# A change to a kernel

A Trainium2 kernel in raw Bass. Each change is traced through the code before it is run; then its result is given, and at the end why.

## The inputs

From the reference program:

~~~python
kernel_name = 'mk_metaformer_d1_conv_nhwc512_r4_652646'
~~~

The reference program's inputs, by name, type and shape:

~~~text
x: float32 [1, 32, 128, 128]
L0_conv_z2: float32 [1, 32, 128, 128]
L0_conv_z3: float32 [1, 32, 128, 128]
L0_conv_ln1_w: float32 [32]
L0_conv_ln1_b: float32 [32]
L0_conv_ln2_w: float32 [32]
L0_conv_ln2_b: float32 [32]
L0_conv_ln3_w: float32 [32]
L0_conv_ln3_b: float32 [32]
L0_conv_ln5_w: float32 [32]
L0_conv_ln5_b: float32 [32]
L0_conv_l1_w: float32 [32, 32]
L0_conv_l1_b: float32 [32]
L0_conv_l2_w: float32 [32, 32]
L0_conv_l2_b: float32 [32]
L0_conv_l3_w: float32 [32, 32]
L0_conv_l3_b: float32 [32]
L0_conv_l4_w: float32 [32, 32]
L0_conv_l4_b: float32 [32]
L0_conv_l5_w: float32 [32, 32]
L0_conv_l5_b: float32 [32]
L0_conv_g1_w: float32 [32, 32]
L0_conv_g1_b: float32 [32]
L0_conv_g2_w: float32 [32, 32]
L0_conv_g2_b: float32 [32]
L0_conv_g3_w: float32 [32, 32]
L0_conv_g3_b: float32 [32]
L0_conv_g4_w: float32 [32, 32]
L0_conv_g4_b: float32 [32]
L0_conv_g5_w: float32 [32, 32]
L0_conv_g5_b: float32 [32]
L0_ffn_W_g: float32 [128, 8]
L0_ffn_w1: float32 [8, 128, 512]
L0_ffn_b1: float32 [8, 512]
L0_ffn_w2: float32 [8, 512, 128]
L0_ffn_b2: float32 [8, 128]
~~~

## The kernel

This version passes the check below. Parts that the changes do not touch are left out, as marked.

~~~python
from contextlib import ExitStack
import concourse.bass as bass
from concourse import mybir
ALU = mybir.AluOpType
ACT = mybir.ActivationFunctionType
F32 = mybir.dt.float32
BF16 = mybir.dt.bfloat16
I32 = mybir.dt.int32
AX = mybir.AxisListType
P = 128
C = 32
Q = P // C
# ... lines 13 to 17 left out
E_ = 8
# ... lines 19 to 30 stand in the diff
        def sb(name, shape, dt=F32):
            return ctx.enter_context(nc.sbuf_tensor(name, shape, dt))
# ... lines 33 to 39 stand in the diff
        ZB = sb("ZB", [P, C, P])
        ZD = sb("ZD", [P, P, C])
        p2T = sb("p2T", [P, C, P])
        p3T = sb("p3T", [P, C, P])
        z12, z13 = Z2, Z3
        R = sb("R", [P, SLOTS, Q, C])
        RS = sb("RS", [P, SLOTS, Q, C])
# ... lines 47 to 52 left out
        ZDf = ZD[:].rearrange("p a b -> p (a b)")
# ... lines 54 to 58 left out
        ident = sb("ident", [P, P])
# ... lines 60 to 68 left out
        st = sb("st", [P, 8, C])
# ... lines 70 to 73 left out
        Zt = ZB[:].rearrange("p a b -> p (a b)").rearrange("p (j c) -> p j c", c=C)
# ... lines 75 to 84 stand in the diff
        BIASES = [(5, 7, 6, 0), (7, 9, 6, 256), (9, 10, 7, 0), (4, 5, 7, 128), (0, 4, 5, 0)]
        NORM = [1, 2, 3, 0, 0]
        w1s = Z2.rearrange("p c j -> p (c j)")
        w2s = Z3.rearrange("p c j -> p (c j)")
# ... lines 89 to 145 stand in the diff
            "cenz sqz varz lnz rnz zn z_one z_plus "
            "pr2 sg2 gate2 pr3 sg3 gate3 "
            "xbn xst xrs z1 z1a z1_bias amu acen asq avar ars anorm "
            "t1 t1c t1d pra sga gata g5mm g5s tz tzc tzd ein einc "
# ... lines 150 to 156 stand in the diff
            act.wait_ge(s[done], before + 1)
            act.activation(out, out, ACT.Exp, scale=-0.5).then_inc(s[done], 1)
        def z1(eng, a, b, signal):
            eng.wait_ge(s["xrs"], 2)
            for c in range(a, b):
                eng.tensor_scalar(ZA[:, c, :], X[:, c, :], st[:, 2, c:c + 1], st[:, 6, c:c + 1],
# ... lines 163 to 182 left out
            pool.tensor_tensor(xs, xs, sig5[:, 16 * n:16 * n + 16, :], ALU.add).then_inc(s["x2"], 1)
        def row_stats(dve, eps, tag, base):
            me, mo, ve, vo = bn[:, :, 1], bn[:, :, 4], bn[:, :, 2], bn[:, :, 5]
            dve.tensor_tensor(st[:, 0, :], me, mo, ALU.add).then_inc(s[tag], 1)
            dve.tensor_tensor(st[:, 1, :], me, mo, ALU.subtract).then_inc(s[tag], 1)
            dve.tensor_tensor(st[:, 3, :], ve, vo, ALU.add).then_inc(s[tag], 1)
            dve.wait_ge(s[tag], base + 3)
            dve.tensor_scalar(st[:, 2, :], st[:, 0, :], 0.5, None, ALU.mult)
            dve.scalar_tensor_tensor(st[:, 4, :], st[:, 1, :], 0.25, st[:, 1, :], ALU.mult, ALU.mult)\
                .then_inc(s[tag], 1)
# ... lines 193 to 224 stand in the diff
        def logits(pe, h):
            pe.wait_ge(s["txlc"], 4 * h + 4)
            for g in range(4):
                c = 16 * h + 4 * g
                mm = pe.matmul(bank[6 + h][32 * g:32 * g + 32, :], wg_cen[:],
                               XT[:, c:c + 4, :].rearrange("p c i -> p (c i)"), start=True, stop=True)
            mm.then_inc(s["lgt"], 1)
        def logits_turned(pe, h):
            pe.wait_ge(s["lgc"], h + 1)
            for v in range(4):
                mm = pe.transpose(bank[1 + h][:, v * P:(v + 1) * P], lgT[:, h, v * P:(v + 1) * P], ident[:])
            mm.then_inc(s["lgx"], 1)
        @block.sync
        def _(sp):
# ... lines 239 to 248 left out
            sp.dma_start(X[:, :, :], x_v).then_inc(s["x_in"], 16)
            for q in range(Q):
                sp.dma_start(Z3[q * C:(q + 1) * C, :, :], z3[0, :, q * C:(q + 1) * C, :]).then_inc(s["z3_in"], 16)
            for q in range(Q):
                sp.dma_start(BD[q * C:(q + 1) * C, :, q, :], conv_b[0:NA, :].partition_broadcast(C))\
                    .then_inc(s["bd_in"], 16)
# ... lines 255 to 280 stand in the diff
            pool.wait_ge(s["ones_set"], 1)
            pool.affine_select(out=ident[:], in_=ident[:], compare_op=ALU.not_equal, fill=1.0, base=0,
                               pattern=[[-1, P]], channel_multiplier=1).then_inc(s["ones_set"], 1)
            pool.memset(onec[:], 1.0).then_inc(s["z_one"], 1)
            pool.memset(lower[:], 1.0).then_inc(s["cst"], 1)
            pool.wait_ge(s["cst"], 1)
            pool.affine_select(out=lower[:], in_=lower[:], compare_op=ALU.is_gt, fill=0.0, base=0,
                               pattern=[[1, P]], channel_multiplier=-1).then_inc(s["cst"], 1)
# ... lines 289 to 299 stand in the diff
            pool.tensor_tensor(bsum, bsum, bhi[:], ALU.subtract).then_inc(s["b_step"], 1)
# ... lines 301 to 303 left out
            pool.tensor_tensor(bsum, bsum, bmid[:], ALU.subtract).then_inc(s["b_step"], 1)
# ... lines 305 to 317 left out
            for k in range(NCH):
                d = slice(k * CH, (k + 1) * CH)
                pool.tensor_tensor(ZD[:, d, :], ZA[:, :, d].rearrange("p c j -> p j c"),
                                   rsd[:, d].unsqueeze(2).to_broadcast([P, CH, C]), ALU.mult).then_inc(s["anorm"], 1)
# ... lines 322 to 349 stand in the diff
                pe.wait_ge(s["z2a_in" if g < 4 else "z2b_in" if g < 8 else "z3_in"], 64)
# ... lines 351 to 375 left out
            def proj(z, tag, a, m, before):
# ... lines 377 to 385 left out
                for h in range(2):
                    mm = pe.matmul(o[:, 256 * h:256 * h + 256], z[:, 2 * m + h, :],
# ... lines 388 to 472 left out
            def proj5(n):
# ... lines 474 to 480 left out
                for v in range(4):
                    mm = pe.matmul(o[:, v * P:(v + 1) * P], T5[:, 4 * n + v, :], RS[:, 9].rearrange("p q c -> p (q c)"),
# ... lines 483 to 489 left out
            for n in range(8):
# ... lines 491 to 493 left out
                for v in range(4):
                    mm = pe.transpose(bank[4 + n % 2][:, v * P:(v + 1) * P], X[:, 4 * n + v, :], ident[:])
                mm.then_inc(s["txl"], 1)
# ... lines 497 to 499 left out
            logits_turned(pe, 0)
# ... lines 501 to 538 stand in the diff
            act.wait_ge(s["mh_set"], 7)
# ... lines 540 to 566 left out
            def t1_copy(n):
                act.wait_ge(s["t1"], n + 1)
                act.activation(ZB[:, 4 * n:4 * n + 4, :].rearrange("p a b -> p (a b)"), bank[n % 2][:, :], ACT.Copy,
                               bias=1.0)\
                    .then_inc(s["t1c"], 1)
            for m in range(16):
                sigma("2", m, 0)
                if m < (C - Z1_ACT) // 2:
                    act.wait_ge(s["z1_bias"], 1)
                    for c in range(Z1_ACT + 2 * m, Z1_ACT + 2 * m + 2):
                        act.activation(ZA[:, c, :], X[:, c, :], ACT.Identity, scale=st[:, 6, c:c + 1],
                                       bias=st[:, 4, c:c + 1]).then_inc(s["z1a"], 1)
# ... lines 579 to 638 left out
            for n in range(-2, 10):
                for stage, ahead in ((t5_copy, 2), (square5, 1), (rsqrt5, 0)):
                    if 0 <= n + ahead < 8:
                        stage(n + ahead)
                if 0 <= n - 2 < 8:
                    elu_exp(act, n - 2)
# ... lines 645 to 654 stand in the diff
                               ACT.Copy).then_inc(s["txlc"], 1)
                if n == 6:
# ... lines 657 to 689 stand in the diff
            dve.memset(wg_cen[:], 0.0).then_inc(s["wgz"], 1)
            dve.memset(BD[:], 0.0).then_inc(s["r_zero"], 1)
            dve.memset(pick3[:], 0.0).then_inc(s["mh_set"], 1)
# ... lines 693 to 699 stand in the diff
            for k in range(3):
                dve.memset(pick3[32 * k:32 * k + 1, :], 1.0).then_inc(s["mh_set"], 1)
            for q in range(Q):
                d = slice(q * C, (q + 1) * C)
                dve.memset(blk[d, d], 1.0 / C).then_inc(s["mh_set"], 1)
# ... lines 705 to 793 left out
                    dve.tensor_tensor(wg_cen[:, 0:E_], wg[:], bank[1][:, 0:E_], ALU.subtract).then_inc(s["wg_set"], 1)
# ... lines 795 to 833 left out
            dve.scalar_tensor_tensor(st[:, 4, :], st[:, 2, :], -1.0, st[:, 6, :], ALU.mult, ALU.mult)\
                .then_inc(s["xl_bias"], 1)
            done = [0]
            def step(ins):
                ins.then_inc(s["rt_"], 1)
# ... lines 839 to 966 stand in the diff
# ... lines 967 to 987 left out
~~~

## The check

Each version is built for the chip and then run in the instruction-level simulator with its race detector on. The run must end, and the outputs must be finite and agree with the reference within bounds. A version can fail by a data race, a semaphore race, a deadlock, NaN or inf, wrong values, a read of memory that it has not written, or a refusal by the build. The simulator fills memory that was never written with NaN and refuses most reads of bytes that still belong to an earlier tile.

## Change 1, to the kernel above

~~~diff
--- before.py
+++ after.py
@@ -19,12 +19,14 @@
 F = 512
 K_ = F // P
 TOP = 2
-BODY = 8
-TILES = TOP * C + E_ - 1
-BODIES = -(-TILES // BODY)
-ROWS_ = BODIES * BODY + 4
-AHEAD = 7
+HALF = C + E_ - 2
+TILES = 2 * HALF
 RING = 8
+SIDE = 8
+ROW = P + SIDE
+WIDE = P + ROW
+RS_, BIAS_, P_LO, P_HI, TO_B, TO_OUT = range(6)
+NOWHERE = 8000
 EPS_C, EPS = 1e-6, 1e-5
 def build(nc, x, z2, z3, conv_w, conv_b, ln_p, W_g, w1, b1, w2, b2, out):
     with ExitStack() as ctx:
@@ -33,7 +35,9 @@
         def sem(name):
             return ctx.enter_context(nc.semaphore(name))
         bank = [ctx.enter_context(nc.psum_tensor(f"bank{i}", [P, 512], F32)) for i in range(8)]
-        X = sb("X", [P, C, P])
+        XR = sb("XR", [P, C, ROW])
+        X = XR[:, :, SIDE:ROW]
+        XRi = XR[:].rearrange("p c w -> p (c w)").bitcast(I32).rearrange("p (c w) -> p c w", c=C)
         Z23 = sb("Z23", [P, 2, C, P])
         Z2, Z3 = Z23[:, 0], Z23[:, 1]
         ZA = sb("ZA", [P, C, P])
@@ -75,10 +79,8 @@
         T5 = p2T
         elu_b = p3T[:].rearrange("p a b -> p (a b)")[:, 0:2048].rearrange("p (k n f) -> p k n f", k=2, n=2)
         um, ue = elu_b[:, 0], elu_b[:, 1]
-        PARTS = [(0, 8), (8, 16), (16, 24), (24, 28), (28, 32)]
         Z1_ACT = 24
-        XL_ACT = 20
-        PIECES = 4
+        PIECES = 2
         NZ = 16
         cen_bank = [0, 1, 4, 5, 6, 7]
         proj_bank = [6, 7, 4, 5]
@@ -89,57 +91,55 @@
         b1r = sb("b1r", [E_ * K_, P])
         b1T = sb("b1T", [P, E_ * K_])
         b2s = sb("b2s", [P, E_ * P])
-        XL = ZB
         XT = p2T
-        BH = p3T[:].rearrange("p a b -> p (a b)").bitcast(BF16).rearrange("p (r n) -> p r n", n=TOP * C)
-        AW = sb("AW", [P, 2, TILES, TOP * C], BF16)
-        count_r = ZDf.bitcast(BF16).rearrange("p (r n) -> p r n", n=TOP * C)
+        BH = p3T[:].rearrange("p a b -> p (a b)").bitcast(BF16)[:, 0:P * C].rearrange("p (r n) -> p r n", n=C)
+        AW = sb("AW", [P, 2, HALF, C], BF16)
+        count_r = ZDf.bitcast(BF16)[:, 0:P * C].rearrange("p (r n) -> p r n", n=C)
         wg = sb("wg", [P, E_])
         wg_cen = sb("wg_cen", [P, 32])
         lgT = sb("lgT", [P, 2, 4 * P])
         mean_p = sb("mean_p", [P, P])
         ZAf = ZA[:].rearrange("p a b -> p (a b)")
-        rt = ZAf[:, 0:12 * C * E_].rearrange("p (k n) -> p k n", k=12)
-        te = ZAf[:, 12 * C * E_:12 * C * E_ + ROWS_ * E_].rearrange("p (t e) -> p t e", e=E_)
-        rs_ = sb("rs_", [P, 10, C])
-        re_ = sb("re_", [P, 8, E_])
-        prob = sb("prob", [P, TOP, C])
+        rt = ZAf.rearrange("p (k n) -> p k n", k=8)
+        te = ZB[:].rearrange("p a b -> p (a b)")[:, 0:TILES * E_].rearrange("p (t e) -> p t e", e=E_)
+        rs_ = sb("rs_", [P, 14, C])
+        pp = sb("pp", [P, 6, C])
+        re_ = sb("re_", [P, 10, TOP, E_])
+        ntile = sb("ntile", [P, 2, TOP * E_], I32)
         slot = sb("slot", [P, TOP, C])
-        sloti = sb("sloti", [P, 3, TOP * C], I32)
-        slota = sb("slota", [P, 2, TOP * C], BF16)
-        M_ = sb("M_", [P, C * E_], BF16)
+        sloti = sb("sloti", [P, 3, C], I32)
+        slota = sb("slota", [P, 2, C], BF16)
+        cnt = sb("cnt", [P, TOP * E_], BF16)
         lower = sb("lower", [P, P], BF16)
         ones = sb("ones", [P, P], BF16)
         iota_w = sb("iota_w", [P, P])
         iota_p = sb("iota_p", [P, 1])
-        spare = sb("spare", [P, TILES])
-        cnum = sb("cnum", [P, TOP * C], BF16)
+        cnum = sb("cnum", [P, C], BF16)
         w8 = sb("w8", [P, E_])
-        thr = sb("thr", [P, C])
-        zero256 = sb("zero256", [P, C * E_])
-        vt = sb("vt", [P, 6, TILES])
-        idx = sb("idx", [P, TOP, TILES], I32)
-        tef = sb("tef", [P, ROWS_])
-        tile_e = sb("tile_e", [P, ROWS_], I32)
-        gix = sb("gix", [P, RING, 1], I32)
-        six = sb("six", [P, RING, 1], I32)
+        zeros = sb("zeros", [P, TOP * C * E_])
+        vt = sb("vt", [P, 3, HALF])
+        idx = sb("idx", [P, HALF], I32)
+        tef = sb("tef", [P, TILES])
+        tile_e = sb("tile_e", [P, TILES], I32)
         XTf = XT[:].rearrange("p c i -> p (c i)")
-        xg = XTf[:, 0:1024].rearrange("p (n h) -> p n h", n=RING)
         xgT = sb("xgT", [P, 2, P])
+        yb = sb("yb", [P, 2, P])
         hs = XTf[:, 1024:2048].rearrange("p (n f) -> p n f", n=2)
         hg = XTf[:, 2048:3072].rearrange("p (n f) -> p n f", n=2)
         w1t = XTf[:, 3072:4096].rearrange("p (n f) -> p n f", n=2)
-        in_tile = XTf.bitcast(BF16)[:, 0:TILES * TOP * C].rearrange("p (t n) -> p t n", t=TILES)
-        ys = sb("ys", [P, RING, P])
-        Y1, Y2 = p2T, p3T
-        xrows = nc.dram_tensor("xrows", (C * P, P), F32)
-        yrows = nc.dram_tensor("yrows", ((TOP * C + TILES) * P, P), F32)
+        in_tile = XTf.bitcast(BF16)[:, 0:HALF * C].rearrange("p (t n) -> p t n", t=HALF)
+        ring = sb("ring", [P, RING, WIDE])
+        ringi = ring[:].rearrange("p n w -> p (n w)").bitcast(I32).rearrange("p (n w) -> p n w", n=RING)
+        blank = sb("blank", [P, WIDE])
+        blanki = blank[:].bitcast(I32)
+        xrows = nc.dram_tensor("xrows", (C * P + 1, ROW), F32)
+        brows = nc.dram_tensor("brows", (HALF * P, WIDE), F32)
         g_in = [sem(f"g_in{i}") for i in range(RING)]
-        y_in = [sem(f"y_in{i}") for i in range(10)]
+        b_in = [sem(f"b_in{i}") for i in range(RING)]
         sct = [sem(f"sct{i}") for i in range(RING)]
         s = {n: sem(n) for n in (
-            "w_in xr_out tbn tst trs wg_in wg_sum wg_set xlp xla xl_bias txl txlc wgz lgt lgc lgx rt_ rex wk rank vmm aw_set ve idx_set te_set cst b1_in b1_turned b1_set count_set "
-            "ftx fxc fw1 fm1 fad fge fm2 fy fsi fgi pool_go y_scaled y_sum fin").split()}
+            "w_in xr_out tbn tst trs wg_in wg_sum wg_set xl_bias txl txlc wgz lgt lgc lgx rt_ dd ds rex es ep2 pg p_set side_set blank_set blank_out wk rank vmm aw_set ve idx_set te_set cst b1_in b1_turned b1_set count_set "
+            "ftx fxn fxc fw1 fm1 fad fge fm2 fyb fy").split()}
         s |= {n: sem(n) for n in (
             "ones_set r_zero diag_in lnp_in braw_in bd_in x_in z2a_in z2b_in z3_in "
             "consts lnb_set bd_set bias_mm bsum_set b_step bb_set rs_set mh_set "
@@ -150,7 +150,7 @@
             "t5 t5c t5d cen5 sq5 var5 ln5 rn5 norm5 pr5 u5 um5 ue5 y5 x2 out_done").split()}
         block = ctx.enter_context(nc.Block())
         x_v = x.rearrange("a c i j -> i (a c) j")
-        out_v = out.rearrange("a c i j -> i (a c) j")
+        out_rows = out.rearrange("a c i j -> (a c i) j")
         def rsqrt(act, out, v, ready, count, done, before):
             act.wait_ge(s[ready], count)
             act.activation(out, v, ACT.Ln).then_inc(s[done], 1)
@@ -193,32 +193,25 @@
             dve.tensor_scalar(st[:, 7, :], st[:, 3, :], 1.0 / P, eps, ALU.mult, ALU.add).then_inc(s[tag], 1)
             dve.wait_ge(s[tag], base + 5)
             dve.tensor_tensor(st[:, 5, :], st[:, 7, :], st[:, 4, :], ALU.add).then_inc(s[tag], 1)
-        def past(eng, signal, r, n):
-            if not isinstance(r, int) or BODY * r + n > 0:
-                eng.wait_ge(signal, BODY * r + n)
-        expert_of = {}
-        def load_experts(eng, r, quad):
+        def past(eng, signal, n):
+            if n > 0:
+                eng.wait_ge(signal, n)
+        def load_experts(eng, expert_of, quad):
             _, vals = nc.values_load_multi_w_load_instructions(
-                tile_e[0:1, bass.ds(BODY * r + 4 * quad, 4)], engines=(eng.engine,), min_val=0, max_val=E_ - 1,
+                tile_e[0:1, 4 * quad:4 * quad + 4], engines=(eng.engine,), min_val=0, max_val=E_ - 1,
                 skip_runtime_bounds_check_because="the table's entries are a count of 0 to 8, cut at 7")
             for n, v in enumerate(vals):
                 expert_of[4 * quad + n] = v
-        def tiles(eng, experts, *stages):
-            def body(r, first):
-                for n in range(first, BODY if not isinstance(r, int) else min(BODY, TILES - BODY * r)):
-                    if experts and n == 0:
-                        load_experts(eng, r, 0)
-                    if experts and n >= 0 and n % 4 == 1:
-                        load_experts(eng, r, n // 4 + 1)
-                    for stage, ahead in stages:
-                        if not isinstance(r, int) or 0 <= BODY * r + n + ahead < TILES:
-                            stage(r, n + ahead)
-            if experts:
-                load_experts(eng, 0, 0)
-            body(0, -AHEAD)
-            with eng.Fori(1, BODIES - 1) as r:
-                body(r, 0)
-            body(BODIES - 1, 0)
+        def tiles(eng, expert_of, *stages):
+            load_experts(eng, expert_of, 0)
+            for t in range(-2, TILES):
+                if t >= 0 and t % 4 == 1 and t // 4 + 1 < TILES // 4:
+                    load_experts(eng, expert_of, t // 4 + 1)
+                for stage, ahead in stages:
+                    if 0 <= t + ahead < TILES:
+                        stage(t + ahead)
+        def reused(t):
+            return 16 * (t // RING)
         def busy_work(pe, n):
             for _ in range(n):
                 pe.matmul(bank[3][:, :], blk[:], RS[:, 0:4].rearrange("p s q c -> p (s q c)"), start=True, stop=True)
@@ -255,26 +248,28 @@
             sp.dma_start(b1r[:], b1.rearrange("e (k f) -> (e k) f", k=K_)).then_inc(s["b1_in"], 16)
             sp.dma_start(wg[:], W_g).then_inc(s["wg_in"], 16)
             sp.dma_start(b2s[:], b2.rearrange("e h -> (e h)").partition_broadcast(P)).then_inc(s["w_in"], 16)
+            sp.wait_ge(s["blank_set"], 3)
+            sp.dma_start(brows.ap().rearrange("(t p) w -> p t w", p=P),
+                         blank[:].unsqueeze(1).to_broadcast([P, HALF, WIDE])).then_inc(s["blank_out"], 16)
+            sp.dma_start(xrows.ap()[C * P:C * P + 1, :], blank[0:1, P:WIDE]).then_inc(s["blank_out"], 16)
             sp.wait_ge(s["ein"], 8)
             sp.dma_start(w1s.rearrange("p (e f) -> p e f", e=E_), w1.rearrange("e h f -> h e f")).then_inc(s["w_in"], 16)
             sp.dma_start(w2s.rearrange("p (e k h) -> p e k h", e=E_, h=P), w2.rearrange("e (k p) h -> p e k h", p=P))\
                 .then_inc(s["w_in"], 16)
-            xr = xrows.ap().rearrange("(c i) j -> i c j", i=P)
-            for n in range(4):
-                sp.wait_ge(s["xla"], min(8 * n + 8, XL_ACT))
-                if 8 * n + 8 > XL_ACT:
-                    sp.wait_ge(s["xlp"], 8 * n + 8 - XL_ACT)
-                sp.dma_start(xr[:, 8 * n:8 * n + 8, :], XL[:, 8 * n:8 * n + 8, :]).then_inc(s["xr_out"], 16)
+            sp.wait_ge(s["side_set"], 3)
+            sp.wait_ge(s["p_set"], 2)
+            sp.wait_ge(s["x2"], 8)
+            sp.dma_start(xrows.ap()[0:C * P, :].rearrange("(i c) w -> i (c w)", c=C),
+                         XR[:].rearrange("p c w -> p (c w)")).then_inc(s["xr_out"], 16)
+            for u in range(RING):
+                sp.wait_ge(sct[u], 16 * -(-(HALF - u) // RING))
+            for t in range(HALF, TILES):
+                if t >= HALF + RING:
+                    sp.wait_ge(sct[t % RING], reused(t))
+                sp.dma_start(ring[:, t % RING, :], brows.ap()[(t - HALF) * P:(t - HALF + 1) * P, :])\
+                    .then_inc(b_in[t % RING], 16)
             for u in range(RING):
                 sp.wait_ge(sct[u], 16 * -(-(TILES - u) // RING))
-            yr = yrows.ap()[0:TOP * C * P, :].rearrange("(k c i) j -> k i c j", k=TOP, i=P)
-            for n, (a, b) in enumerate(PARTS):
-                for k, Y in reversed(list(enumerate((Y1, Y2)))):
-                    sp.dma_start(Y[:, a:b, :], yr[k][:, a:b, :]).then_inc(y_in[2 * n + k], 16)
-            for n, (a, b) in enumerate(PARTS):
-                sp.wait_ge(s["fin"], n + 1)
-                sp.dma_start(out_v[:, a:b, :], X[:, a:b, :]).then_inc(s["out_done"], 16)
-            sp.wait_ge(s["out_done"], 16 * len(PARTS))
         @block.gpsimd
         def _(pool):
             pool.memset(ident[:], 0.0).then_inc(s["ones_set"], 1)
@@ -289,11 +284,15 @@
             imp = dict(allow_small_or_imprecise_dtypes=True)
             pool.iota(iota_w[:], pattern=[[1, P]], base=0, channel_multiplier=0, **imp).then_inc(s["cst"], 1)
             pool.iota(iota_p[:], pattern=[[0, 1]], base=0, channel_multiplier=1, **imp).then_inc(s["cst"], 1)
-            pool.iota(spare[:], pattern=[[P, TILES]], base=(TOP * C + 1) * P, channel_multiplier=1, **imp)\
-                .then_inc(s["cst"], 1)
-            pool.iota(cnum[:], pattern=[[1, TOP * C]], base=1, channel_multiplier=0, **imp).then_inc(s["cst"], 1)
+            pool.iota(cnum[:], pattern=[[1, C]], base=1, channel_multiplier=0, **imp).then_inc(s["cst"], 1)
             pool.iota(w8[:], pattern=[[-1, E_]], base=E_, channel_multiplier=0, **imp).then_inc(s["cst"], 1)
-            pool.iota(thr[:], pattern=[[P, C]], base=0, channel_multiplier=0, **imp).then_inc(s["cst"], 1)
+            pool.iota(XRi[:, :, TO_OUT], pattern=[[P, C]], base=0, channel_multiplier=1).then_inc(s["cst"], 1)
+            pool.memset(XR[:, :, TO_OUT + 1:SIDE], 0.0).then_inc(s["cst"], 1)
+            pool.memset(blank[:], 0.0).then_inc(s["blank_set"], 1)
+            pool.wait_ge(s["blank_set"], 1)
+            for k in (TO_B, TO_OUT):
+                pool.iota(blanki[:, P + k:P + k + 1], pattern=[[0, 1]], base=NOWHERE, channel_multiplier=0)\
+                    .then_inc(s["blank_set"], 1)
             pool.wait_ge(s["bsum_set"], 1)
             pool.tensor_copy(bhi[:], bsum).then_inc(s["b_step"], 1)
             pool.wait_ge(s["b_step"], 1)
@@ -322,28 +321,51 @@
             for n in range(7):
                 x_add(pool, n)
             pool.wait_ge(s["ein"], 8)
-            pool.iota(count_r, pattern=[[1, P], [0, TOP * C]], base=0, channel_multiplier=0, **imp)\
+            pool.iota(count_r, pattern=[[1, P], [0, C]], base=0, channel_multiplier=0, **imp)\
                 .then_inc(s["count_set"], 1)
             pool.wait_ge(s["trs"], 2)
-            for c in range(XL_ACT, C):
-                pool.tensor_scalar(XL[:, c, :], X[:, c, :], st[:, 2, c:c + 1], st[:, 6, c:c + 1],
-                                   ALU.subtract, ALU.mult).then_inc(s["xlp"], 1)
-            def gather(r, n):
-                pool.wait_ge(s["fgi"], BODY * r + n + 1)
-                past(pool, s["ftx"], r, n - RING + 1)
-                pool.sem_inc(s["pool_go"], 1)
-                pool.indirect_dma_start(out=xg[:, n % RING, :], out_offset=None, in_=xrows.ap(),
-                                        in_offset=bass.IndirectOffsetOnAxis(ap=gix[:, n % RING, :], axis=0))\
-                    .then_inc(g_in[n % RING], 16)
-            def scatter(r, n):
-                pool.wait_ge(s["fsi"], BODY * r + n + 1)
-                pool.wait_ge(s["fy"], BODY * r + n + 1)
-                pool.sem_inc(s["pool_go"], 1)
-                pool.indirect_dma_start(out=yrows.ap(), in_=ys[:, n % RING, :], in_offset=None,
-                                        out_offset=bass.IndirectOffsetOnAxis(ap=six[:, n % RING, :], axis=0))\
-                    .then_inc(sct[n % RING], 16)
-            pool.wait_ge(s["xr_out"], 64)
-            tiles(pool, False, (gather, AHEAD), (scatter, 0))
+            pool.tensor_copy(XR[:, :, RS_], st[:, 6, :]).then_inc(s["side_set"], 1)
+            pool.wait_ge(s["dd"], 2)
+            pool.tensor_tensor(rt[:, 5, 0:C * E_].rearrange("p (c e) -> p c e", e=E_),
+                               rt[:, 0, 0:C * E_].rearrange("p (c e) -> p c e", e=E_),
+                               st[:, 6, :].unsqueeze(2).to_broadcast([P, C, E_]), ALU.mult).then_inc(s["ds"], 1)
+            pool.wait_ge(s["xl_bias"], 1)
+            pool.tensor_copy(XR[:, :, BIAS_], st[:, 4, :]).then_inc(s["side_set"], 1)
+            pool.wait_ge(s["es"], 3)
+            pool.wait_ge(s["ep2"], 3)
+            p1, p2, first_lo, first_hi = rs_[:, 8, :], rs_[:, 9, :], rs_[:, 10, :], rs_[:, 11, :]
+            for k, (g, p) in enumerate(((first_lo, p1), (first_hi, p2), (first_hi, p1), (first_lo, p2))):
+                pool.tensor_tensor(pp[:, k, :], g, p, ALU.mult).then_inc(s["pg"], 1)
+            pool.wait_ge(s["pg"], 4)
+            pool.tensor_tensor(XR[:, :, P_LO], pp[:, 0, :], pp[:, 1, :], ALU.add).then_inc(s["p_set"], 1)
+            pool.tensor_tensor(XR[:, :, P_HI], pp[:, 2, :], pp[:, 3, :], ALU.add).then_inc(s["p_set"], 1)
+            def gather(t):
+                if t >= RING:
+                    pool.wait_ge(sct[t % RING], reused(t))
+                pool.indirect_dma_start(out=ring[:, t % RING, P:WIDE], out_offset=None, in_=xrows.ap(),
+                                        in_offset=bass.IndirectOffsetOnAxis(ap=idx[:, t:t + 1], axis=0))\
+                    .then_inc(g_in[t % RING], 16)
+            def scatter(t):
+                pool.wait_ge(s["fy"], t + 1)
+                if t < HALF:
+                    pool.indirect_dma_start(
+                        out=brows.ap(), in_=ring[:, t % RING, :], in_offset=None,
+                        out_offset=bass.IndirectOffsetOnAxis(ap=ringi[:, t % RING, P + TO_B:P + TO_B + 1], axis=0),
+                        bounds_check=HALF * P - 1, oob_is_err=False).then_inc(sct[t % RING], 16)
+                else:
+                    pool.indirect_dma_start(
+                        out=out_rows, in_=ring[:, t % RING, ROW:WIDE], in_offset=None,
+                        out_offset=bass.IndirectOffsetOnAxis(ap=ringi[:, t % RING, P + TO_OUT:P + TO_OUT + 1], axis=0),
+                        bounds_check=C * P - 1, oob_is_err=False).then_inc(sct[t % RING], 16)
+            pool.wait_ge(s["xr_out"], 16)
+            pool.wait_ge(s["blank_out"], 32)
+            pool.wait_ge(s["idx_set"], 3)
+            for t in range(RING):
+                gather(t)
+            for t in range(TILES):
+                scatter(t)
+                if RING <= t + 6 < HALF:
+                    gather(t + 6)
         @block.tensor
         def _(pe):
             def centre(g):
@@ -501,38 +523,43 @@
             logits_turned(pe, 1)
             pe.wait_ge(s["wk"], 1)
             pe.wait_ge(s["mh_set"], 14)
-            pe.matmul(bank[7][:, 0:256], lower[:], M_[:], start=True, stop=True)
-            pe.matmul(bank[7][:, 256:512], ones[:], M_[:], start=True, stop=True).then_inc(s["rank"], 1)
-            for n in range(TOP * C):
-                piece = TOP * C // PIECES
+            pe.matmul(bank[7][:, 0:TOP * E_], lower[:], cnt[:], start=True, stop=True)
+            pe.matmul(bank[7][:, TOP * E_:2 * TOP * E_], ones[:], cnt[:], start=True, stop=True)\
+                .then_inc(s["rank"], 1)
+            for n in range(C):
+                piece = C // PIECES
                 if n % piece == 0:
                     pe.wait_ge(s["aw_set"], n // piece + 1)
                     pe.wait_ge(s["vmm"], 3 * (n // piece + 1))
-                mm = pe.matmul(bank[0][:, 0:2 * TILES], BH[:, :, n], AW[:, :, :, n].rearrange("p a t -> p (a t)"),
-                               start=(n == 0), stop=(n == TOP * C - 1))
+                mm = pe.matmul(bank[0][:, 0:2 * HALF], BH[:, :, n], AW[:, :, :, n].rearrange("p a t -> p (a t)"),
+                               start=(n == 0), stop=(n == C - 1))
             mm.then_inc(s["ve"], 1)
-            pe.wait_ge(s["te_set"], 3)
-            def x_turn(r, n):
-                pe.wait_ge(g_in[n % RING], 16 * (BODY // RING * r + n // RING + 1))
-                past(pe, s["fxc"], r, n - 1)
-                pe.transpose(bank[n % 2][:, 0:P], xg[:, n % RING, :], ident[:]).then_inc(s["ftx"], 1)
-            def up(r, n):
-                pe.wait_ge(s["fxc"], BODY * r + n + 1)
-                past(pe, s["fad"], r, n - 1)
-                pe.wait_ge(s["fw1"], BODY * r + n + 1)
+            pe.wait_ge(s["te_set"], 4)
+            expert_of = {}
+            def x_turn(t):
+                if t < HALF:
+                    pe.wait_ge(s["fxn"], t + 1)
+                else:
+                    pe.wait_ge(b_in[t % RING], 16 * ((t - HALF) // RING + 1))
+                past(pe, s["fxc"], t - 1)
+                pe.transpose(bank[t % 2][:, 0:P], ring[:, t % RING, 0:P], ident[:]).then_inc(s["ftx"], 1)
+            def up(n):
+                pe.wait_ge(s["fxc"], n + 1)
+                past(pe, s["fad"], n - 1)
+                pe.wait_ge(s["fw1"], n + 1)
                 for k in range(K_):
                     mm = pe.matmul(bank[2 + n % 2][:, k * P:(k + 1) * P], w1t[:, n % 2, k * P:(k + 1) * P],
                                    xgT[:, n % 2, :], start=True, stop=True)
                 mm.then_inc(s["fm1"], 1)
-            def down(r, n):
+            def down(n):
                 e = expert_of[n]
-                pe.wait_ge(s["fge"], BODY * r + n + 1)
-                past(pe, s["fy"], r, n - 1)
+                pe.wait_ge(s["fge"], n + 1)
+                past(pe, s["fyb"], n - 1)
                 for k in range(K_):
                     mm = pe.matmul(bank[6 + n % 2][:, 0:P], hg[:, n % 2, k * P:(k + 1) * P],
                                    w2s[:, bass.ds(e * F + k * P, P)], start=(k == 0), stop=(k == K_ - 1))
                 mm.then_inc(s["fm2"], 1)
-            tiles(pe, True, (x_turn, 2), (up, 1), (down, 0))
+            tiles(pe, expert_of, (x_turn, 2), (up, 1), (down, 0))
         @block.scalar
         def _(act):
             act.preload_act_table_set("natural_log_exp_and_others")
@@ -645,10 +672,6 @@
             def logits_copy(h):
                 act.wait_ge(s["lgt"], h + 1)
                 act.activation(lgT[:, h, :], bank[6 + h][:, :], ACT.Copy).then_inc(s["lgc"], 1)
-            def x_normed(a, b):
-                for c in range(a, b):
-                    act.activation(XL[:, c, :], X[:, c, :], ACT.Identity, scale=st[:, 6, c:c + 1],
-                                   bias=st[:, 4, c:c + 1]).then_inc(s["xla"], 1)
             for n in range(8):
                 act.wait_ge(s["txl"], n + 1)
                 act.activation(XT[:, 4 * n:4 * n + 4, :].rearrange("p a b -> p (a b)"), bank[4 + n % 2][:, :],
@@ -657,33 +680,35 @@
                     logits_copy(0)
             logits_copy(1)
             rsqrt(act, st[:, 6, :], st[:, 5, :], "tst", 6, "trs", 0)
-            act.wait_ge(s["xl_bias"], 1)
-            x_normed(0, 4)
-            act.wait_ge(s["rt_"], 4)
-            act.activation(rt[:, 1, :], rt[:, 0, :], ACT.Exp).then_inc(s["rex"], 1)
-            x_normed(4, XL_ACT)
+            act.wait_ge(s["ds"], 1)
+            act.activation(rt[:, 6, 0:C * E_], rt[:, 5, 0:C * E_], ACT.Exp).then_inc(s["rex"], 1)
+            act.wait_ge(s["ep2"], 1)
+            act.activation(rs_[:, 7, :], rs_[:, 6, :], ACT.Exp).then_inc(s["ep2"], 1)
             for g in range(PIECES):
-                n = slice(g * TOP * C // PIECES, (g + 1) * TOP * C // PIECES)
+                n = slice(g * C // PIECES, (g + 1) * C // PIECES)
                 act.wait_ge(s["vmm"], 3 * g + 1)
                 act.activation(AW[:, 1, :, n], in_tile[:, :, n], ACT.Copy, scale=iota_p[:, 0:1])\
                     .then_inc(s["aw_set"], 1)
             act.preload_act_table_set("gelu_and_others")
-            act.wait_ge(s["te_set"], 3)
+            act.wait_ge(s["te_set"], 4)
             act.wait_ge(s["w_in"], 48)
-            def gelu(r, n):
-                act.wait_ge(s["fad"], BODY * r + n + 1)
-                past(act, s["fm2"], r, n - 1)
+            expert_of = {}
+            def gelu(n):
+                act.wait_ge(s["fad"], n + 1)
+                past(act, s["fm2"], n - 1)
                 act.activation(hg[:, n % 2, :], hs[:, n % 2, :], ACT.Gelu).then_inc(s["fge"], 1)
-            def w1_copy(r, n):
+            def w1_copy(n):
                 e = expert_of[n]
-                past(act, s["fm1"], r, n - 1)
+                past(act, s["fm1"], n - 1)
                 act.activation(w1t[:, n % 2, :], w1s[:, bass.ds(e * F, F)], ACT.Copy).then_inc(s["fw1"], 1)
-            tiles(act, True, (w1_copy, 2), (gelu, 1))
-            for n, (a, b) in enumerate(PARTS):
-                act.wait_ge(y_in[2 * n + 1], 16)
-                for c in range(a, b):
-                    act.activation(Y2[:, c, :], Y2[:, c, :], ACT.Copy, scale=prob[:, 1, c:c + 1])\
-                        .then_inc(s["y_scaled"], 1)
+            def x_normed(t):
+                if t < HALF:
+                    x = ring[:, t % RING, :]
+                    act.wait_ge(g_in[t % RING], 16 * (t // RING + 1))
+                    act.activation(x[:, 0:P], x[:, ROW:WIDE], ACT.Identity, scale=x[:, P + RS_:P + RS_ + 1],
+                                   bias=x[:, P + BIAS_:P + BIAS_ + 1]).then_inc(s["fxn"], 1)
+            x_normed(0)
+            tiles(act, expert_of, (w1_copy, 2), (x_normed, 3), (gelu, 1))
         @block.vector
         def _(dve):
             dve.memset(R[:], 0.0).then_inc(s["r_zero"], 1)
@@ -693,7 +718,7 @@
             dve.memset(epsc[:], EPS).then_inc(s["mh_set"], 1)
             dve.memset(BB[:], 0.0).then_inc(s["mh_set"], 1)
             dve.memset(ones[:], 1.0).then_inc(s["mh_set"], 1)
-            dve.memset(zero256[:], 0.0).then_inc(s["mh_set"], 1)
+            dve.memset(zeros[:], 0.0).then_inc(s["mh_set"], 1)
             dve.memset(mean_p[:], 1.0 / P).then_inc(s["mh_set"], 1)
             dve.memset(blk[:], 0.0).then_inc(s["mh_set"], 1)
             dve.wait_ge(s["mh_set"], 7)
@@ -839,128 +864,144 @@
                 done[0] += 1
                 dve.wait_ge(s["rt_"], done[0])
             def ce(k):
-                return rt[:, k, :].rearrange("p (c e) -> p c e", e=E_)
+                return rt[:, k, 0:C * E_].rearrange("p (c e) -> p c e", e=E_)
             def over_e(v):
                 return v.unsqueeze(2).to_broadcast([P, C, E_])
             def over_c(v):
                 return v.unsqueeze(1).to_broadcast([P, C, E_])
+            def kec(k):
+                return rt[:, k, :].rearrange("p (k e c) -> p k e c", k=TOP, e=E_)
             dve.wait_ge(s["cst"], 8)
             dve.wait_ge(s["lgx"], 2)
-            L = ce(7)
+            D, m1 = ce(0), rs_[:, 0, :]
             for h in range(2):
-                step(dve.tensor_tensor(
-                    L[:, 16 * h:16 * h + 16, :].rearrange("p (g v) e -> p g v e", g=4),
-                    bank[1 + h][:, :].rearrange("p (v g e) -> p g v e", v=4, g=4)[:, :, :, 0:E_],
-                    st[:, 6, 16 * h:16 * h + 16].rearrange("p (g v) -> p g v", g=4).unsqueeze(3)
-                    .to_broadcast([P, 4, 4, E_]), ALU.mult))
-            step(dve.tensor_reduce(rs_[:, 0, :], L, AX.X, ALU.max))
-            step(dve.tensor_tensor(ce(0), L, over_e(rs_[:, 0, :]), ALU.subtract))
+                L = bank[1 + h][:, :].rearrange("p (v g e) -> p g v e", v=4, g=4)[:, :, :, 0:E_]
+                m1h = m1[:, 16 * h:16 * h + 16].rearrange("p (g v) -> p g v", g=4)
+                step(dve.tensor_reduce(m1h, L, AX.X, ALU.max))
+                dve.tensor_tensor(D[:, 16 * h:16 * h + 16, :].rearrange("p (g v) e -> p g v e", g=4), L,
+                                  m1h.unsqueeze(3).to_broadcast([P, 4, 4, E_]), ALU.subtract).then_inc(s["dd"], 1)
+            dve.wait_ge(s["dd"], 2)
+            r1, m2, r2, R2 = rs_[:, 1, :], rs_[:, 2, :], rs_[:, 3, :], rs_[:, 4:6, :]
+            step(dve.scalar_tensor_tensor(ce(1), D, 0.0, over_c(w8[:]), ALU.is_equal, ALU.mult))
+            step(dve.tensor_reduce(r1, ce(1), AX.X, ALU.max))
+            step(dve.tensor_tensor(ce(2), over_c(w8[:]), over_e(r1), ALU.is_equal))
+            step(dve.scalar_tensor_tensor(ce(1), ce(2), -1e30, D, ALU.mult, ALU.add))
+            step(dve.tensor_reduce(m2, ce(1), AX.X, ALU.max))
+            step(dve.tensor_tensor(ce(2), ce(1), over_e(m2), ALU.is_equal))
+            step(dve.tensor_tensor(ce(2), ce(2), over_c(w8[:]), ALU.mult))
+            step(dve.tensor_reduce(r2, ce(2), AX.X, ALU.max))
+            dve.tensor_tensor(R2[:, 0, :], r1, r2, ALU.max).then_inc(s["rt_"], 1)
+            dve.tensor_tensor(R2[:, 1, :], r1, r2, ALU.min).then_inc(s["rt_"], 1)
+            done[0] += 2
+            dve.wait_ge(s["rt_"], done[0])
+            hot, incl, excl = kec(3), kec(4), kec(7)
+            for k in range(TOP):
+                dve.tensor_tensor(hot[:, k], w8[:].unsqueeze(2).to_broadcast([P, E_, C]),
+                                  R2[:, k, :].unsqueeze(1).to_broadcast([P, E_, C]), ALU.is_equal)\
+                    .then_inc(s["rt_"], 1)
+            done[0] += 2
+            dve.wait_ge(s["rt_"], done[0])
+            step(dve.tensor_tensor_scan(rt[:, 4, :], rt[:, 3, :], zeros[:], 0.0, ALU.add, ALU.add))
+            step(dve.tensor_tensor(re_[:, 0], incl[:, :, :, C - 1], incl[:, :, :, 0], ALU.subtract))
+            dve.tensor_tensor(cnt[:].rearrange("p (k e) -> p k e", k=TOP), re_[:, 0], hot[:, :, :, 0], ALU.add)\
+                .then_inc(s["wk"], 1)
+            dve.tensor_tensor(rt[:, 7, :], rt[:, 4, :], rt[:, 3, :], ALU.subtract).then_inc(s["rt_"], 1)
+            done[0] += 1
+            p1, p2, first_lo, first_hi = rs_[:, 8, :], rs_[:, 9, :], rs_[:, 10, :], rs_[:, 11, :]
+            dve.tensor_tensor(rs_[:, 6, :], m2, st[:, 6, :], ALU.mult).then_inc(s["ep2"], 1)
+            dve.tensor_tensor(first_lo, r1, r2, ALU.is_gt).then_inc(s["es"], 1)
+            dve.tensor_tensor(first_hi, r1, r2, ALU.is_lt).then_inc(s["es"], 1)
             dve.wait_ge(s["rex"], 1)
-            step(dve.tensor_reduce(rs_[:, 1, :], ce(1), AX.X, ALU.add))
-            step(dve.reciprocal(rs_[:, 2, :], rs_[:, 1, :]))
-            step(dve.tensor_tensor(ce(2), ce(1), over_e(rs_[:, 2, :]), ALU.mult))
+            dve.tensor_reduce(rs_[:, 12, :], ce(6), AX.X, ALU.add).then_inc(s["es"], 1)
+            dve.wait_ge(s["es"], 3)
+            step(dve.reciprocal(p1, rs_[:, 12, :]))
+            dve.wait_ge(s["rank"], 1)
+            nt, low = bank[7][:, TOP * E_:2 * TOP * E_], bank[7][:, 0:TOP * E_]
+            step(dve.tensor_scalar(ntile[:, 0, :], nt, float(P - 1), None, ALU.add))
+            step(dve.tensor_scalar(ntile[:, 1, :], ntile[:, 0, :], 7, None, ALU.logical_shift_right))
             for k in range(TOP):
-                src, hot = ce(2 + k), ce(4 + k)
-                step(dve.tensor_reduce(prob[:, k, :], src, AX.X, ALU.max))
-                step(dve.tensor_tensor(ce(6), src, over_e(prob[:, k, :]), ALU.is_equal))
-                step(dve.tensor_tensor(ce(6), ce(6), over_c(w8[:]), ALU.mult))
-                step(dve.tensor_reduce(rs_[:, 3, :], ce(6), AX.X, ALU.max))
-                step(dve.tensor_tensor(hot, over_c(w8[:]), over_e(rs_[:, 3, :]), ALU.is_equal))
-                if k + 1 < TOP:
-                    step(dve.scalar_tensor_tensor(ce(3), hot, -2.0, src, ALU.mult, ALU.add))
-            dve.tensor_tensor(M_[:], rt[:, 4, :], rt[:, 5, :], ALU.add).then_inc(s["wk"], 1)
-            dve.wait_ge(s["rank"], 1)
-            ec = [rt[:, k, :].rearrange("p (e c) -> p e c", c=C) for k in range(12)]
-            step(dve.tensor_copy(ec[6], bank[7][:, 256:512].rearrange("p (c e) -> p e c", e=E_)))
-            step(dve.tensor_tensor_scan(rt[:, 7, :], rt[:, 6, :], zero256[:], 0.0, ALU.add, ALU.add))
-            step(dve.tensor_tensor(rt[:, 8, :], rt[:, 7, :], rt[:, 6, :], ALU.subtract))
-            step(dve.tensor_tensor(re_[:, 0, :], ec[7][:, :, C - 1], ec[8][:, :, 0], ALU.subtract))
-            step(dve.tensor_tensor(ec[9], re_[:, 0, :].unsqueeze(2).to_broadcast([P, E_, C]),
-                                   thr[:].unsqueeze(1).to_broadcast([P, E_, C]), ALU.is_gt))
-            step(dve.tensor_reduce(re_[:, 1, :], ec[9], AX.X, ALU.add))
-            step(dve.tensor_tensor_scan(re_[:, 2, :], re_[:, 1, :], zero256[:, 0:E_], 0.0, ALU.add, ALU.add))
-            step(dve.tensor_tensor(re_[:, 3, :], re_[:, 2, :], re_[:, 1, :], ALU.subtract))
-            step(dve.scalar_tensor_tensor(re_[:, 4, :], re_[:, 3, :], float(P), ec[8][:, :, 0], ALU.mult, ALU.subtract))
-            step(dve.tensor_tensor(ec[10], ec[8], re_[:, 4, :].unsqueeze(2).to_broadcast([P, E_, C]), ALU.add))
-            step(dve.tensor_tensor(ce(11), bank[7][:, 0:256].rearrange("p (c e) -> p c e", e=E_),
-                                   rt[:, 10, :].rearrange("p (e c) -> p c e", c=C), ALU.add))
+                dve.tensor_tensor_scan(re_[:, 1, k, :], ntile[:, 1, k * E_:(k + 1) * E_], zeros[:, 0:E_], 0.0,
+                                       ALU.add, ALU.add).then_inc(s["rt_"], 1)
+            done[0] += 2
+            dve.wait_ge(s["rt_"], done[0])
+            step(dve.tensor_tensor(re_[:, 2], re_[:, 1], ntile[:, 1, :].rearrange("p (k e) -> p k e", k=TOP),
+                                   ALU.subtract))
+            step(dve.scalar_tensor_tensor(re_[:, 3], re_[:, 2], float(P), low.rearrange("p (k e) -> p k e", k=TOP),
+                                          ALU.mult, ALU.add))
+            step(dve.tensor_tensor(re_[:, 4], re_[:, 3], excl[:, :, :, 0], ALU.subtract))
             for k in range(TOP):
-                step(dve.tensor_tensor(ce(6), ce(4 + k), ce(11), ALU.mult))
-                step(dve.tensor_reduce(slot[:, k, :], ce(6), AX.X, ALU.add))
-            step(dve.tensor_copy(sloti[:, 0, :], slot[:].rearrange("p k c -> p (k c)")))
-            step(dve.tensor_scalar(sloti[:, 1, :], sloti[:, 0, :], 7, None, ALU.logical_shift_right))
-            step(dve.tensor_scalar(sloti[:, 2, :], sloti[:, 0, :], P - 1, None, ALU.bitwise_and))
-            step(dve.tensor_copy(slota[:], sloti[:, 1:3, :]))
-            n2 = TOP * C
+                step(dve.tensor_tensor(kec(1)[:, k], excl[:, k], re_[:, 4, k, :].unsqueeze(2).to_broadcast([P, E_, C]),
+                                       ALU.add))
+                step(dve.tensor_tensor(kec(2)[:, k], kec(1)[:, k], hot[:, k], ALU.mult))
+                step(dve.tensor_reduce(slot[:, k, :], kec(2)[:, k].rearrange("p e c -> p c e"), AX.X, ALU.add))
+                if k == 0:
+                    step(dve.tensor_copy(sloti[:, 0, :], slot[:, 0, :]))
+                    dve.tensor_scalar(sloti[:, 1, :], sloti[:, 0, :], 7, None, ALU.logical_shift_right)\
+                        .then_inc(s["rt_"], 1)
+                    dve.tensor_scalar(sloti[:, 2, :], sloti[:, 0, :], P - 1, None, ALU.bitwise_and)\
+                        .then_inc(s["rt_"], 1)
+                    done[0] += 2
+                    dve.wait_ge(s["rt_"], done[0])
+                    step(dve.tensor_copy(slota[:], sloti[:, 1:3, :]))
+                else:
+                    dve.tensor_copy(XRi[:, :, TO_B], slot[:, 1, :]).then_inc(s["side_set"], 1)
+            dve.wait_ge(s["ep2"], 2)
+            dve.tensor_tensor(p2, rs_[:, 7, :], p1, ALU.mult).then_inc(s["ep2"], 1)
             def same(out, what, count, n):
                 return dve.tensor_tensor(out, what.unsqueeze(1).to_broadcast([P, count, n]),
                                          count_r[:, 0:count, 0:n], ALU.is_equal)
             dve.wait_ge(s["count_set"], 1)
             for g in range(PIECES):
-                n = slice(g * n2 // PIECES, (g + 1) * n2 // PIECES)
-                same(in_tile[:, :, n], slota[:, 0, n], TILES, n2 // PIECES).then_inc(s["vmm"], 1)
-                same(BH[:, :, n], slota[:, 1, n], P, n2 // PIECES).then_inc(s["vmm"], 1)
+                n = slice(g * C // PIECES, (g + 1) * C // PIECES)
+                same(in_tile[:, :, n], slota[:, 0, n], HALF, C // PIECES).then_inc(s["vmm"], 1)
+                same(BH[:, :, n], slota[:, 1, n], P, C // PIECES).then_inc(s["vmm"], 1)
                 dve.wait_ge(s["vmm"], 3 * g + 1)
                 dve.tensor_tensor(AW[:, 0, :, n], in_tile[:, :, n],
-                                  cnum[:, n].unsqueeze(1).to_broadcast([P, TILES, n2 // PIECES]), ALU.mult)\
+                                  cnum[:, n].unsqueeze(1).to_broadcast([P, HALF, C // PIECES]), ALU.mult)\
                     .then_inc(s["vmm"], 1)
-            dve.tensor_tensor(te, re_[:, 2, :].unsqueeze(1).to_broadcast([P, ROWS_, E_]),
-                              iota_w[:, 0:ROWS_].unsqueeze(2).to_broadcast([P, ROWS_, E_]), ALU.is_le)\
-                .then_inc(s["te_set"], 1)
-            dve.wait_ge(s["te_set"], 1)
+            for k in range(TOP):
+                dve.tensor_tensor(te[:, k * HALF:(k + 1) * HALF, :],
+                                  re_[:, 1, k, :].unsqueeze(1).to_broadcast([P, HALF, E_]),
+                                  iota_w[:, 0:HALF].unsqueeze(2).to_broadcast([P, HALF, E_]), ALU.is_le)\
+                    .then_inc(s["te_set"], 1)
+            dve.wait_ge(s["te_set"], 2)
             dve.tensor_reduce(tef[:], te, AX.X, ALU.add).then_inc(s["te_set"], 1)
-            dve.wait_ge(s["te_set"], 2)
+            dve.wait_ge(s["te_set"], 3)
             dve.tensor_scalar(tile_e[:], tef[:], float(E_ - 1), None, ALU.min).then_inc(s["te_set"], 1)
             dve.wait_ge(s["ve"], 1)
-            step(dve.tensor_copy(vt[:, 0, :], bank[0][:, TILES:2 * TILES]))
-            step(dve.scalar_tensor_tensor(vt[:, 1, :], bank[0][:, 0:TILES], float(P), vt[:, 0, :], ALU.mult, ALU.add))
-            dve.tensor_scalar(vt[:, 5, :], vt[:, 1, :], -float(P), 0.0, ALU.add, ALU.max).then_inc(s["idx_set"], 1)
-            dve.scalar_tensor_tensor(vt[:, 2, :], vt[:, 1, :], float(P), spare[:], ALU.is_lt, ALU.mult)\
+            dve.tensor_scalar(vt[:, 0, :], bank[0][:, 0:HALF], 1.0, float(C * P + 1), ALU.is_lt, ALU.mult)\
                 .then_inc(s["idx_set"], 1)
-            dve.wait_ge(s["idx_set"], 1)
-            dve.tensor_scalar(vt[:, 4, :], vt[:, 5, :], float(C * P), -float(C * P), ALU.is_ge, ALU.mult)\
-                .then_inc(s["idx_set"], 1)
+            step(dve.tensor_scalar(vt[:, 1, :], bank[0][:, HALF:2 * HALF], float(C), -1.0, ALU.mult, ALU.add))
+            dve.tensor_tensor(vt[:, 2, :], bank[0][:, 0:HALF], vt[:, 1, :], ALU.add).then_inc(s["idx_set"], 1)
             dve.wait_ge(s["idx_set"], 2)
-            dve.scalar_tensor_tensor(idx[:, 1, :], vt[:, 1, :], -float(P), vt[:, 2, :], ALU.add, ALU.add)\
-                .then_inc(s["idx_set"], 1)
-            dve.wait_ge(s["idx_set"], 3)
-            dve.tensor_tensor(idx[:, 0, :], vt[:, 5, :], vt[:, 4, :], ALU.add).then_inc(s["idx_set"], 1)
-            dve.wait_ge(s["idx_set"], 5)
+            dve.tensor_tensor(idx[:], vt[:, 2, :], vt[:, 0, :], ALU.add).then_inc(s["idx_set"], 1)
             dve.wait_ge(s["w_in"], 48)
-            def gather_index(r, n):
-                if not isinstance(r, int) or BODY * r + n >= RING:
-                    dve.wait_ge(g_in[n % RING], 16 * (BODY // RING * r + n // RING))
-                dve.tensor_copy(gix[:, n % RING, :], idx[:, 0, bass.ds(BODY * r + n, 1)]).then_inc(s["fgi"], 1)
-            def scatter_index(r, n):
-                if not isinstance(r, int) or BODY * r + n >= RING:
-                    dve.wait_ge(sct[n % RING], 16 * (BODY // RING * r + n // RING))
-                dve.tensor_copy(six[:, n % RING, :], idx[:, 1, bass.ds(BODY * r + n, 1)]).then_inc(s["fsi"], 1)
-            def x_copy(r, n):
-                dve.wait_ge(s["ftx"], BODY * r + n + 1)
-                past(dve, s["fm1"], r, n - 1)
+            dve.wait_ge(s["te_set"], 4)
+            expert_of = {}
+            def x_copy(n):
+                dve.wait_ge(s["ftx"], n + 1)
+                past(dve, s["fm1"], n - 1)
                 dve.tensor_copy(xgT[:, n % 2, :], bank[n % 2][:, 0:P]).then_inc(s["fxc"], 1)
-            def add_b1(r, n):
+            def add_b1(n):
                 e = expert_of[n]
-                dve.wait_ge(s["fm1"], BODY * r + n + 1)
-                past(dve, s["fge"], r, n - 1)
+                dve.wait_ge(s["fm1"], n + 1)
+                past(dve, s["fge"], n - 1)
                 dve.tensor_tensor(hs[:, n % 2, :].rearrange("p (k t) -> p k t", k=K_),
                                   bank[2 + n % 2][:, :].rearrange("p (k t) -> p k t", k=K_),
                                   b1T[:, bass.ds(e * K_, K_)].unsqueeze(2).to_broadcast([P, K_, P]), ALU.add)\
                     .then_inc(s["fad"], 1)
-            def add_b2(r, n):
+            def add_b2(n):
                 e = expert_of[n]
-                dve.wait_ge(s["fm2"], BODY * r + n + 1)
-                dve.tensor_tensor(ys[:, n % RING, :], bank[6 + n % 2][:, 0:P], b2s[:, bass.ds(e * P, P)], ALU.add)\
-                    .then_inc(s["fy"], 1)
-            tiles(dve, True, (gather_index, AHEAD), (x_copy, 2), (add_b1, 1), (scatter_index, 0), (add_b2, 0))
-            for n, (a, b) in enumerate(PARTS):
-                dve.wait_ge(y_in[2 * n], 16)
-                for c in range(a, b):
-                    dve.scalar_tensor_tensor(X[:, c, :], Y1[:, c, :], prob[:, 0, c:c + 1], X[:, c, :],
-                                             ALU.mult, ALU.add).then_inc(s["y_sum"], 1)
-                dve.wait_ge(s["y_sum"], b)
-                dve.wait_ge(s["y_scaled"], b)
-                dve.tensor_tensor(X[:, a:b, :], X[:, a:b, :], Y2[:, a:b, :], ALU.add).then_inc(s["fin"], 1)
+                dve.wait_ge(s["fm2"], n + 1)
+                past(dve, s["fy"], n - 1)
+                dve.tensor_tensor(yb[:, n % 2, :], bank[6 + n % 2][:, 0:P], b2s[:, bass.ds(e * P, P)], ALU.add)\
+                    .then_inc(s["fyb"], 1)
+                x = ring[:, n % RING, :]
+                p = P + (P_LO if n < HALF else P_HI)
+                dve.wait_ge(s["fyb"], n + 1)
+                dve.scalar_tensor_tensor(x[:, ROW:WIDE], yb[:, n % 2, :], x[:, p:p + 1], x[:, ROW:WIDE],
+                                         ALU.mult, ALU.add).then_inc(s["fy"], 1)
+            tiles(dve, expert_of, (x_copy, 2), (add_b1, 1), (add_b2, 0))
 def kernel(**inputs):
     import numpy as np
     import concourse.bacc as _bacc
~~~

### Trace

1. Hunks in order.
 - Constants: HALF = 32+8-2 = 38, TILES = 76, RING = 8, ROW = 136, WIDE = 264, NOWHERE = 8000.
 - Buffers: X becomes a view of XR [P,32,136]; AW, BH and count_r shrink; rt has 8 planes of 512; te moves to ZB; ring, blank, yb, pp, ntile, cnt and zeros are new; the DRAM tensors are xrows (4097 rows) and brows (4864 rows).
 - Semaphores: b_in, dd, ds, es, ep2, pg, p_set, side_set, blank_set, blank_out, fxn and fyb come in; y_in, fgi, fsi, pool_go, y_scaled, y_sum, fin, xla and xlp go.
 - Helpers: `tiles` is unrolled over t = -2..75.
 - sp: blank stores, one xrows store, B-row loads into the ring.
 - Pool: side columns, gathers, two kinds of scatter.
 - PE: rank matmuls, index matmuls, x_turn with two kinds of source.
 - ACT: exps, x_normed per tile.
 - DVE: routing, idx, add_b2 with the weighted sum.

2. Space. Per partition, XR adds 1024 B, ring in place of ys adds 8448-4096 = 4352, and blank 1056, yb 1024, zeros 1024, pp 768, rs_ 512 and re_ 384 are added. AW falls from 2·71·64·2 = 18176 to 4864. The total shrinks.

3. Side columns of XR: are all eight written before `xrows` is stored? RS_ and BIAS_ come from Pool (side_set 2), TO_B from DVE (side_set 3), P_LO and P_HI from Pool (p_set 2), TO_OUT and columns 6-7 from Pool on cst. sp does not wait on cst, but DVE's side_set increment follows `dve.wait_ge(s["cst"], 8)`. The cst count is lower 2, iota_w, iota_p, cnum, w8, TO_OUT, memset = 8. The wait for 3 on side_set is the total of both engines, so no partial mix meets it.

4. Routing. r = 8-e, so R2[0] is the lower expert. The scan over 512 elements gives incl; cnt = incl[C-1]-incl[0]+hot[0]. The rank matmuls fill bank 7 columns 0:16 and 16:32; the second start clears bits, not data, as the Trainium skill's PSUM page states. Slot = excl - excl[...,0] + low + 128·first tile. Only seven experts can occur in each half, so at most floor((4096+7·127)/128) = 38 tiles are needed, equal to HALF. The ntile pair turns n into (n+127)>>7. This closes with correct slots.

5. Probabilities. p1 = 1/sum exp(D·rs), p2 = exp(m2·rs)·p1. ep2 goes 1 (DVE), 2 (ACT after waiting 1), 3 (DVE after waiting 2). es is incremented by DVE alone, to 3. Does any wait close a cycle? Pool's ds needs dd 2; ACT's rex needs ds; DVE raises ep2 to 1 before it waits rex. No cycle appears there.

6. Indices. bank 0 holds c+1 and i; vt1 = 32i-1, vt2 = 32i+c. The xrows layout "(i c) w" puts that row there. An empty slot gives -1+4097 = 4096, the row that sp stores from blank. idx_set: two increments, wait 2, then the third; Pool waits 3. In a blank row TO_B = TO_OUT = 8000, above both bounds 4863 and 4095, so it is dropped.

7. te_set counts 2, 3, 4, and PE, ACT and DVE all wait 4 before `load_experts`. Quad q+1 is loaded at t = 4q+1, and the earliest user is w1_copy(4q+4) at t = 4q+2. The last load is at t = 69, quad 18, covering tiles 72..75. This closes.

8. Ring in the first half. Gathers 0..7 are issued up front; scatter(t) is followed by gather(t+6) for t = 2..31, so 8..37. gather(8) waits sct[0] ≥ 16, and scatter(0) gives it. Middle: gather(20) waits sct[4] ≥ 32, from scatters 4 and 12. On ACT at t the order is w1_copy(t+2), x_normed(t+3), gelu(t+1). x_normed(t+3) needs gather(t+3), issued after scatter(t-3), which needs gelu(t-3), executed earlier. No cycle in this half.

9. The turn between halves. Is tile 38 loadable while PE's pipeline still holds 36 and 37? sp's lines:
 `for u in range(RING): sp.wait_ge(sct[u], 16 * -(-(HALF - u) // RING))`
 u = 4: -(-34//8) = 5, so 80, from scatters 4, 12, 20, 28, 36. u = 5: -(-33//8) = 5, so 80, from 5, 13, 21, 29, 37. u = 6: 4, so 64. The load of tile 38, the only first source of b_in[6], is behind all of these.

10. PE's order is `tiles(pe, expert_of, (x_turn, 2), (up, 1), (down, 0))`. At t = 35 it issues x_turn(37), up(36), down(35). At t = 36 the first stage is x_turn(38). Since 38 < HALF is false, it executes `pe.wait_ge(b_in[t % RING], 16 * ((t - HALF) // RING + 1))`, that is b_in[6] ≥ 16. down(36) and then down(37) come later in the same PE stream.

11. Can scatter(36) be finished without down(36)? Pool's scatter(36) waits `s["fy"]` ≥ 37. fy's 37th increment is add_b2(36), which waits fm2 ≥ 37 and then fyb. fm2's 37th increment is on the last matmul of down(36), behind x_turn(38). So x_turn(38) → b_in[6] → sp's sct[4] ≥ 80 → scatter(36) → fy 37 → fm2 37 → down(36) → behind x_turn(38). That is a cycle.

12. Could PE pass the wait? The Trainium skill's tensor engine page allows only LDWEIGHTS to be pulled ahead; MATMULs start and complete in program order. The transpose of tile 38 is such a matmul, and its semaphore wait stands ahead of down(36) in PE's own stream. No other increment of b_in[6] exists, since the loop over `range(HALF, TILES)` reaches slot 6 next at t = 46. Nor can an sct increment come from elsewhere: Pool scatters in tile order. The cycle holds on every schedule and for every input.

13. Later places. The sp waits for t ≥ 46 use 16·(t//8): for 46, slot 6 has 6, 14, 22, 30, 38, so 80, consistent. bank 0 is reused by x_turn(0) only after fxn 1, which follows idx_set 3, so DVE's reads are done. ZB for te is written after lgx and count_set, when earlier users are past. Blank stores to brows precede scatters by blank_out 32. Some lines using X are left out; the printed ones index it as an AP legally.

14. Ranking. Races, values, first writes and space closed in steps 2 to 8 and 13. The one fault found is certain: execution stops with PE at the transpose of tile 38 while sp waits for the scatters of 36 and 37. The expected first failure is a deadlock at the boundary between the halves.

Verdict before the run: it deadlocks (chance of passing: 3 in 100).

### Result

The version deadlocked.

~~~text
DeadlockException: Deadlock detected!
simulate(): machine quiescent with 5 timeline(s) still parked — deadlock:
  Core 0: PL waits for DVE, DVE waits for PE, PE waits for SP, SP waits for PL.
  Core 0: PL is stuck at I-577 (RegisterMove, just before kernel.py:351): fy (Sem171) is 36 and must be >= 37. DVE I-8085 (TensorScalarPtr, kernel.py:1002) would add 1, but comes 8 instructions after I-8064, where DVE is stuck; 39 more instructions would add to it.
  Core 0: DVE is stuck at I-8064 (EventSemaphore, just before kernel.py:984): ftx (Sem162) is 38 and must be >= 39. PE I-3209 (Matmult, kernel.py:545) would add 1, but comes 1 instruction after I-3208, where PE is stuck; 37 more instructions would add to it.
  Core 0: PE is stuck at I-3208 (EventSemaphore, just before kernel.py:545): b_in6 (Sem114) is 0 and must be >= 16. SP I-100 (DMACopy, kernel.py:269) would add 16, but comes 2 instructions after I-98, where SP is stuck; 4 more instructions would add to it.
  Core 0: SP is stuck at I-98 (EventSemaphore, just before kernel.py:269): sct4 (Sem120) is 64 and must be >= 80. PL I-578 (DMACopy, kernel.py:351) would add 16, but comes 1 instruction after I-577, where PL is stuck; 4 more instructions would add to it.
  Core 0: ACT is stuck at I-6068 (EventSemaphore, just before kernel.py:699): fad (Sem167) is 37 and must be >= 38. DVE I-8068 (TensorTensor, kernel.py:989) would add 1, but comes 4 instructions after I-8064, where DVE is stuck; 38 more instructions would add to it.
~~~

## Trying a fix

Steps 10 to 12 found it: PE waits for `b_in6` (0 of 16), SP for `sct4` (64 of 80), PL for `fy` (36 of 37). `DVE`, stuck on `ftx` 38, also runs ahead. `tiles` must finish one half before starting the other, on every engine.

~~~diff
--- before.py
+++ after.py
@@ -205,10 +205,11 @@
         def tiles(eng, expert_of, *stages):
             load_experts(eng, expert_of, 0)
-            for t in range(-2, TILES):
-                if t >= 0 and t % 4 == 1 and t // 4 + 1 < TILES // 4:
-                    load_experts(eng, expert_of, t // 4 + 1)
-                for stage, ahead in stages:
-                    if 0 <= t + ahead < TILES:
-                        stage(t + ahead)
+            for first in (0, HALF):
+                for t in range(first - 2, first + HALF):
+                    if t >= first and t % 4 == 1 and t // 4 + 1 < TILES // 4:
+                        load_experts(eng, expert_of, t // 4 + 1)
+                    for stage, ahead in stages:
+                        if first <= t + ahead < first + HALF:
+                            stage(t + ahead)
         def reused(t):
             return 16 * (t // RING)
~~~

PE now issues down(36) and down(37), and DVE add_b2(36) and add_b2(37), before either touches tile 38, so scatters 36 and 37 can release SP. Each stage still runs once per tile in ascending order, so every count holds. Quad 10 is loaded at t = 37 of the first pass only, before w1_copy(40). The remaining risk is the second half, which has never run: a race or a wrong value there may have been hidden. Chance of passing: 86 in 100.

The patched version passed the check.

The run confirms the deadlock is gone and the outputs agree; the patched version was not run on a chip. This cures the fault. It gives up issuing `w1_copy(38)` before `gelu(37)`. Draining "on every engine" is not a need: ACT's order blocks nothing. Nor had the second half "never run": ACT, stopped at `gelu(37)`, was already past `w1_copy(38)`. Not quite every stage runs once per tile: the second pass never calls `x_normed(38)`. That changes nothing, since `if t < HALF` makes the call empty.

## Why change 1 failed

An engine's stream stops at an unmet wait, as code and message show. In the earlier kernel the same `(x_turn, 2)` order was safe: every tile came from `xrows`, complete at `xr_out` 64, so no tile's load needed rows that a scatter stores. The Trainium skill's tensor engine page keeps matmuls in program order and its hang page names unsatisfiable waits, so a chip would hang too (not run).

The trace in hindsight. Steps 9 to 12 decided it. The message parks DVE earlier than step 11 follows it, at x_copy(38), which stands before add_b1(37) and add_b2(36); the step's dependencies still hold. Step 12's "No other increment of `b_in[6]` exists" is too strong: the loads of tiles 46, 54, 62 and 70 raise it too, as the message's "4 more instructions" counts. They stand behind the same stuck wait in SP's stream, so the cycle stays. That the first half got as far as it did bears out step 8.

The deadlock itself did not settle the routing, index and blank-row conclusions of steps 3 to 6. The patched version leaves those lines as they were and passes, which bears them out for the inputs of the check. Step 13's "earlier users are past" for ZB rests partly on left-out lines; the pass fits it.

To carry over. When a software pipeline gains a phase that reads what an earlier phase stores, check at the boundary whether a run-ahead stage waits for a store whose producer comes later in the same engine's stream. Write out each engine's order for the last trips before it.
